# A change to a kernel

A Trainium2 kernel in raw Bass. Each change is traced through the code before it is run; then its result is given, and at the end why.

## The inputs

From the reference program:

~~~python
kernel_name = 'mk_macaron_d1_jaxref_r8_1ec511'
~~~

The reference program's inputs, by name, type and shape:

~~~text
L0_attn_x: float32 [2, 512, 512]
L0_attn_norm_w: float32 [512]
L0_attn_in_proj_w: float32 [18560, 512]
L0_attn_conv_w: float32 [10240, 4]
L0_attn_conv_b: float32 [10240]
L0_attn_dt_bias: float32 [128]
L0_attn_A_log: float32 [128]
L0_attn_Dp: float32 [128]
L0_attn_gnorm_w: float32 [8192]
L0_attn_out_proj_w: float32 [512, 8192]
L0_ffn_A: float32 [8, 16, 512]
L0_ffn_B: float32 [8, 512, 16]
L0_ffn_Wr: float32 [8, 512]
L0_ffn_br: float32 [8]
~~~

## The kernel

This version passes the check below. Parts that the changes do not touch are left out, as marked.

~~~python
from contextlib import ExitStack
import concourse.bass as bass
from concourse import mybir
F32 = mybir.dt.float32
F32R = mybir.dt.float32r
ALU = mybir.AluOpType
ACT = mybir.ActivationFunctionType
AX = mybir.AxisListType
LN_EPS = 1e-5
RMS_EPS = 1e-5
EXP_FLOOR = -128.0
def macaron(nc, x, norm_w, in_proj_w, conv_w, conv_b, dt_bias, A_log, Dp, gnorm_w, out_proj_w,
            ffn_A, ffn_B, ffn_Wr, ffn_br, out):
    P = 128
    NB, S, DM = x.shape
    T = NB * S
    NCH = S // P
# ... lines 18 to 20 left out
    DI = out_proj_w.shape[1]
    HP = DI // H
    CD, TAPS = conv_w.shape
    N = P
    G = (CD - DI) // (2 * N)
    TILES = DI // P
    TPG = TILES // G
    CT_ALL = CD // P
# ... lines 29 to 39 left out
    last_d = nc.dram_tensor("chunk_decay", [2 * NB, H], F32, kind="Internal").ap()
    with ExitStack() as ctx:
        sem = lambda name: ctx.enter_context(nc.semaphore(name))
        ps = lambda name, dt=F32: ctx.enter_context(nc.psum_tensor(name, [P, 2, 512], dt))
        size = nc.sbuf_usable_end - nc.sbuf_base - 160
        ctx.enter_context(nc.sbuf_tensor("arena", [P, size // 4], F32))
# ... lines 46 to 60 left out
        YG, yg_at = put("yg", [P, TPG, T], F32)
        YS, _ = put("yg_split", [P, 2, 2, 4, P], F32R)
        WOh, wo_at = put("wo_hi", [P, TPG, DM], F32R)
        WOl, _ = put("wo_lo", [P, TPG, DM], F32R)
# ... lines 65 to 70 left out
        sg, _ = put("silu_gate", [P, T], F32)
        HC, _ = put("hid_dt", [P, NT, P], F32)
        XD, xd_at = put("hid_dt_decay", [P, NB, NCH - 1, P], F32)
        ST, _ = put("states", [P, NB, NCH - 1, P], F32, at=xd_at)
        CSB, csb_at = put("cs_rows", [P, NT, P], F32)
        LM, lm_at = put("scores", [P, 2, NB, NCH, P], F32)
        WTbc = put("wt_bc", [P, 2, 2, KD, P], F32R, at=lm_at)[0]
        E, _ = put("decay_in", [P, NB, NCH, P], F32)
# ... lines 79 to 87 left out
        EL, _ = put("chunk_decays", [P, NB, 2, H], F32)
        SQ, _ = put("sum_sq", [P, T], F32)
        YQ, _ = put("yg_squared", [P, T], F32)
        ident, _ = put("ident", [P, P], F32)
        causal, _ = put("causal", [P, P], F32)
        cw, _ = put("conv_w", [P, CT_ALL, TAPS], F32)
        cb, _ = put("conv_b", [P, CT_ALL], F32)
        Dc, _ = put("D_col", [P, TILES], F32)
        gw, _ = put("gnorm_col", [P, TILES], F32)
# ... lines 97 to 101 left out
        rg, _ = put("rms_factor", [P, NT], F32)
# ... lines 103 to 113 left out
        MX = (Mixture("_first", yg_at, TPG * T * 4), Mixture("_second", ht_at, 2 * KD * T * 4))
# ... lines 115 to 134 left out
        cwr, _ = put("conv_w_rows", [CT_ALL, P * TAPS], F32, at=at); at += P * TAPS * 4
        cbr, _ = put("conv_b_rows", [CT_ALL, P], F32, at=at); at += P * 4
        gwr, _ = put("gnorm_rows", [TILES, P], F32, at=at); at += P * 4
        Drow, _ = put("D_rows", [P, H], F32, at=at); at += H * 4
        assert at <= wo_at + TPG * DM * 4
        at = wo_at + TPG * DM * 4
# ... lines 141 to 147 left out
        assert at <= wo_at + 2 * TPG * DM * 4
        psR, psP, psX, psD = ps("psR"), ps("psP"), ps("psX"), ps("psD")
        BANKS = {"R": psR, "P": psP, "X": psX, "D": psD}
        def family(tag):
            return ({b: [sem(f"{tag}_full_{b}{i}") for i in range(2)] for b in BANKS},
                    {b: [sem(f"{tag}_free_{b}{i}") for i in range(2)] for b in BANKS})
        o_full, o_free = family("once")
        t_full, t_free = o_full, o_free
        l_full, l_free = family("tail")
        PT = {"R": (1, 1), "P": (3, 3), "X": (3, 2), "D": (1, 1)}
        PL = {"R": (1, 2), "P": (2, 2), "X": (1, 1), "D": (5, 5)}
        Y0, XD0, YS0 = 4, 1, 1
        x_in = [sem(f"x_in{i}") for i in range(2)]; nw_in = sem("norm_w_in"); tab_in = sem("tables_in")
        ffw_in = sem("ffn_weights_in")
        rawh_in = sem("raw_hid_in"); rawg_in = sem("raw_gate_in"); rawo_in = sem("raw_out_in")
        rawb_in = sem("raw_b_in"); rawc_in = sem("raw_c_in")
        cs_in = sem("cs_rows_in"); last_in = sem("chunk_decay_in")
        scratch_out = sem("scratch_written"); y_out = sem("result_written")
        ident_ok = sem("identity_made"); const_ok = sem("constants_made"); pool_link = sem("pool_step")
        dve_link = sem("vector_step")
        ln_var = sem("ln_variance"); ln_fac = sem("ln_factor_made")
        xh_ok = sem("normed_made"); smx_in = sem("score_logits_made"); smx_exp = sem("score_exp_made")
        ls_ok = sem("low_scored_made"); xn_sq = sem("xn_squares_summed")
        h_ok = sem("h_made"); xr_ok = sem("residual_and_normed_added"); h_hi = sem("h_hi_made")
        wd_hi = sem("wt_dt_hi_made"); a_exp = sem("A_exp_made"); dt_act = sem("dt_scalar_step")
        cs_ok = sem("running_sums_made"); tok_ok = sem("dt_made")
        wth_hi = sem("wt_hid_hi_made"); wtg_hi = sem("wt_gate_hi_made"); wtb_hi = sem("wt_bc_hi_made")
        wo_hi = sem("wo_hi_made")
        tap_ok = sem("hid_tap_made"); conv_st = sem("hid_conv_step"); hid_ok = sem("hid_made")
        btap_ok = sem("bc_tap_made"); bconv_st = sem("bc_conv_step"); bc_ok = sem("bc_made")
        dif_ok = sem("exponents_made"); e_ok = sem("decay_in_made"); exp_ok = sem("decay_exp_made")
# ... lines 179 to 185 stand in the diff
            def group(g, last):
                tile(TPG * g, 0, g, first=True, end=False, last=False)
                with e.Fori(1, TPG - 1) as s:
                    tile(TPG * g + s, s, g, first=False, end=False, last=False)
                tile(TPG * g + TPG - 1, TPG - 1, g, first=False, end=not last, last=last)
                tail(g, last)
            with e.Fori(0, G - 1) as g:
                group(g, False)
            group(G - 1, True)
        def apart(e):
            e.nop(nofuse=True)
        ONCE = {}
        seen = {(b, i): 0 for b in BANKS for i in range(2)}
        def use(name, b, i):
            ONCE[name] = (b, i, seen[b, i])
            seen[b, i] += 1
        def ffn_weight_uses(f):
            use(f"A{f}", "R", 0); use(f"Wr{f}", "R", 1); use(f"B{f}", "P", 0)
        def ffn_uses(f):
            for k in range(NT):
                use(f"xT{f}{k}", "R", k % 2); use(f"low{f}{k}", "P", k % 2)
            for i in range(2):
                use(f"lsT{f}{i}", "X", i)
            for k in range(NT):
                use(f"ffn{f}{k}", "D", k % 2)
        use("WdT", "D", 1); use("bcW0", "X", 0); use("bcW1", "X", 1); use("tables", "D", 0)
# ... lines 212 to 216 left out
        for i in range(2):
            use(f"dt{i}", "P", i); use(f"bc0{i}", "D", i); use(f"bc1{i}", "X", i)
# ... lines 219 to 224 left out
        for i in range(2):
            use(f"CB{i}", "D", i); use(f"Bt{i}", "X", i)
        before_loop = dict(seen)
        BASE = {b: [seen[b, i] for i in range(2)] for b in BANKS}
        for b, i in seen:
            seen[b, i] += PT[b][i] * TILES - (2 if b == "P" else 0)
# ... lines 231 to 245 left out
        def bank(name):
            b, i, _ = ONCE[name]
            return BANKS[b][:, i, :]
# ... lines 249 to 255 left out
        def rows(e, dst, first, s):
            e.dma_start(dst[:].rearrange("p a d -> p (a d)"),
                         in_proj_w[bass.ds(first, P), :]).then_inc(s, 16)
        @block.sync
        def _(sp):
            def out_cols(t):
                sp.dma_start(raw_o[:], outw_d[:, :, bass.ds(t * P, P)]).then_inc(rawo_in, 16)
            def cs_rows(head):
                sp.dma_start(CSB[:].rearrange("p c i -> p (c i)"), cs_d[bass.ds(head, 1)].to_broadcast([P, T])
# ... lines 265 to 292 left out
            for b in range(NB):
                for c in range(2):
                    k = b * NCH + c + 1
                    sp.dma_start(last_d[2 * b + c].rearrange("(h a) -> h a", a=1),
                                 dtS[6][:, k:k + 1]).then_inc(scratch_out, 16)
            sp.wait_ge(scratch_out, 16 * (1 + 2 * NB))
            sp.wait_ge(h_ok, NT)
            cs_rows(0)
            sp.dma_start(EL[:].rearrange("p b c h -> p (b c h)"),
                         last_d.rearrange("(a k) h -> a (k h)", a=1).to_broadcast([P, 2 * NB * H])).then_inc(last_in, 16)
# ... lines 303 to 308 left out
            def tile(t, s, g, first, end, last):
                def next_head(h):
                    sp.wait_ge(dif_ok, 4 * t + 2 * h + 2)
                    apart(sp)
                    sp.wait_ge(e_ok, 2 * t + h + 1)
                    apart(sp)
# ... lines 315 to 318 left out
                sp.wait_ge(t_full["X"][0], BASE["X"][0] + 3 * t + 1)
                out_cols(t + 1)
                next_head(1)
                sp.wait_ge(t_full["P"][0], BASE["P"][0] + 3 * t + 3)
                rows(sp, raw_h, HID0 + (t + 3) * P, rawh_in)
                sp.wait_ge(t_full["P"][1], BASE["P"][1] + 3 * t + 3)
                rows(sp, raw_g, (t + 2) * P, rawg_in)
            def tail(g, last):
                if last:
                    sp.wait_ge(t_full["X"][1], BASE["X"][1] + PT["X"][1] * TILES)
                    load_mixture(sp, 1)
                    return
                sp.wait_ge(l_full["D"][1], 5 * g + 3)
                apart(sp)
                sp.wait_ge(l_full["X"][1], g + 1)
# ... lines 334 to 341 left out
        def _(pe):
            def transposes(name, blocks, out_ap=None):
                ready(pe, name)
                dst = bank(name) if out_ap is None else out_ap
# ... lines 346 to 358 left out
            def cb(psum, i):
                for c in range(NCH):
                    k = (i * NCH + c) * P
# ... lines 362 to 364 left out
            def b_tok(psum, i):
                for c in range(NCH):
                    k = (i * NCH + c) * P
# ... lines 368 to 377 left out
            def ffn(f):
                m = MX[f]
                for k in range(NT + 1):
# ... lines 381 to 383 left out
                    if k:
# ... lines 385 to 389 left out
                        for a in range(KD):
                            last = pe.matmul(bank(f"low{f}{j}")[:, 0:HR + FH], m.TT[:, j % 2, a], m.AT[:, a],
# ... lines 392 to 395 left out
                for k in range(NT):
# ... lines 397 to 403 left out
                    pe.matmul(bank(f"ffn{f}{k}"), LST[:, k], BTm[:], start=True, stop=True
                              ).then_inc(o_full["D"][k % 2], 1)
            def first_weights():
# ... lines 407 to 413 left out
                for rows in [cwr[:, k::TAPS] for k in range(TAPS)] + [cbr[:], gwr[:]]:
# ... lines 415 to 417 left out
                mm.then_inc(o_full["D"][0], 1)
# ... lines 419 to 428 left out
            def first(name, wt, b):
                ready(pe, name)
                i = ONCE[name]
                project(bank(name), wt, b).then_inc(o_full[i[0]][i[1]], 1)
            freed(pe, "WdT")
            freed(pe, "bcW0")
            for b in range(NB):
                for k in range(NCH * b, NCH * (b + 1)):
# ... lines 437 to 440 left out
            for b in range(NB):
                first(f"bc1{b}", WTf[1], b)
            freed(pe, "hW0")
            for b in range(NB):
# ... lines 445 to 452 left out
            for i in range(2):
                pe.wait_ge(bc_ok, 4)
                ready(pe, f"CB{i}")
                cb(bank(f"CB{i}"), i).then_inc(o_full["D"][i], 1)
                ready(pe, f"Bt{i}")
                b_tok(bank(f"Bt{i}"), i).then_inc(o_full["X"][i], 1)
# ... lines 459 to 461 left out
            def tile(t, s, g, first, end, last):
                def fill(b, i, k):
                    pe.wait_ge(t_free[b][i], BASE[b][i] + PT[b][i] * t + k)
                for b in range(NB):
                    pe.wait_ge(hid_ok, 2 * t + b + 1)
                    fill("R", b, 0)
                    for c in range(NCH):
                        k = (b * NCH + c) * P
# ... lines 470 to 481 left out
                fill("X", 0, 0)
                for a in range(KD):
                    mm = pe.transpose(psX[:, 0, a * P:(a + 1) * P], raw_o[:, a], ident[:])
                mm.then_inc(t_full["X"][0], 1)
# ... lines 486 to 489 left out
                for b in (1, 0):
                    pe.wait_ge(xd_ok, XD0 + 2 * t + b + 1)
                    fill("X", b, 1 - b)
                    for c in range(NCH - 1):
                        mm = pe.matmul(psX[:, b, c * P:(c + 1) * P], BTok[:, b * NCH + c], XD[:, b, c],
                                       start=True, stop=True)
                    mm.then_inc(t_full["X"][b], 1)
# ... lines 497 to 499 left out
                for b in range(NB):
                    fill("D", b, 0)
                    for h in range(2):
                        pe.wait_ge(m_ok[h], 2 * t + b + 1)
                    for c in range(NCH):
                        for h in range(2):
                            rows = slice(h * HP, (h + 1) * HP)
                            mm = pe.matmul(psD[rows, b, c * P:(c + 1) * P], HC[:, b * NCH + c, rows],
                                           LM[:, h, b, c], start=True, stop=True)
                    mm.then_inc(t_full["D"][b], 1)
# ... lines 510 to 523 left out
                for b in range(NB):
                    fill("X", b, 2 - b)
                    if b == 0:
                        fill("X", 1, 1)
                    for c in range(NCH - 1):
                        k = (b * NCH + c + 1) * P
                        mm = pe.matmul(psX[:, b, c * P:(c + 1) * P], ST[:, b, c], CT[:, k:k + P],
                                       start=True, stop=True)
                    mm.then_inc(t_full["X"][b], 1)
            def tail(g, last):
                def ended(b, i):
                    pe.wait_ge(t_free[b][i], BASE[b][i] + PT[b][i] * TPG * (g + 1) - (2 if last and b == "P" else 0))
                def d_use(m):
                    return m // 2 + (1 if m >= 4 and not last else 0)
                def share(m, hf):
                    if hf == 0:
                        if m < 2:
                            ended("D", m)
                        else:
                            pe.wait_ge(l_free["D"][m % 2], 5 * g + d_use(m))
                    pe.wait_ge(ys_ok, YS0 + 2 * NT * g + 2 * m + hf + 1)
                    n = 0
                    for j in range(4):
                        kt = 4 * hf + j
                        for y, w in ((YS[:, hf, 0, j], WOh), (YS[:, hf, 0, j], WOl), (YS[:, hf, 1, j], WOh)):
                            mm = pe.matmul(psD[:, m % 2], y, w[:, kt], start=(hf == 0 and n == 0),
                                           stop=(hf == 1 and n == 11))
                            n += 1
                    mm.then_inc(l_full["D"][m % 2] if hf else ys_used, 1)
                def b_or_c(q, b):
                    if q == 0:
                        if b == 0:
                            pe.wait_ge(l_free["R"][0], g + 1)
                        ended("P", b)
                    else:
                        if b == 0:
                            pe.wait_ge(l_free["R"][1], 2 * g + 1)
                        pe.wait_ge(l_free["P"][b], 2 * g + 1)
                    project(psP[:, b], WTbc[:, q], b).then_inc(l_full["P"][b], 1)
# ... lines 563 to 569 stand in the diff
                ended("X", 0)
                share(0, 0)
                if last:
                    share(0, 1)
                    squares()
                else:
                    for b in range(NB):
                        b_or_c(0, b)
                    share(0, 1)
                    b_or_c(1, 0)
                    squares()
                    b_or_c(1, 1)
                for m in range(1, NT):
                    if m == 4 and not last:
                        pe.wait_ge(bc_ok, 4 * (g + 2))
                        pe.wait_ge(l_free["D"][0], 5 * g + 2)
                        cb(psD[:, 0], 0).then_inc(l_full["D"][0], 1)
                        for i in range(2):
                            ended("X", i)
                            b_tok(psX[:, i], i).then_inc(l_full["X"][i], 1)
                        pe.wait_ge(l_free["D"][1], 5 * g + 2)
                        cb(psD[:, 1], 1).then_inc(l_full["D"][1], 1)
# ... lines 592 to 596 left out
                if not last:
                    for b, i in (("X", 0), ("X", 1), ("P", 0), ("P", 1), ("R", 0), ("R", 1)):
                        pe.wait_ge(l_free[b][i], PL[b][i] * (g + 1))
            every(pe, tile, tail)
            pe.wait_ge(l_free["D"][0], 5 * (G - 1) + 4)
            pe.wait_ge(l_free["D"][1], 5 * (G - 1) + 4)
            ffn(1)
        @block.scalar
        def _(act):
            def tap(dst, src, ct, looped=False):
                if looped:
                    apart(act)
                return act.activation(dst, src, ACT.Identity, scale=cw[:, bass.ds(ct, 1), TAPS - 1],
                                      bias=cb[:, bass.ds(ct, 1)])
# ... lines 611 to 614 left out
            def ffn_weights(f):
                m = MX[f]
                full(act, f"A{f}")
                act.activation(m.AT[:, :, 0:HR], bank(f"A{f}").rearrange("p (a c) -> p a c", a=KD), ACT.Copy
                               ).then_inc(free_sem(f"A{f}"), 1)
                full(act, f"Wr{f}")
                act.activation(m.AT[:, :, HR:], bank(f"Wr{f}")[:, 0:KD * FH].rearrange("p (a c) -> p a c", a=KD),
                               ACT.Copy).then_inc(free_sem(f"Wr{f}"), 1)
                full(act, f"B{f}")
                act.activation(BTm[:], bank(f"B{f}"), ACT.Copy).then_inc(free_sem(f"B{f}"), 1)
            def hi(name, wt, made):
                full(act, name)
                act.activation(flat(wt[:, 0]), bank(name), ACT.Copy).then_inc(made, 1)
            def ffn(f):
# ... lines 629 to 631 left out
                for k in range(NT):
# ... lines 633 to 635 left out
                    act.activation(flat(MX[f].TT[:, k % 2]), bank(f"xT{f}{k}"), ACT.Copy
# ... lines 637 to 644 left out
                for i in range(2):
                    full(act, f"lsT{f}{i}")
                    act.activation(flat(LST[:, 4 * i:4 * i + 4]), bank(f"lsT{f}{i}"),
# ... lines 648 to 659 left out
            for k in range(NT):
                full(act, f"hT{k}")
                act.activation(HTh[:, :, k * P:(k + 1) * P], bank(f"hT{k}").rearrange("p (a c) -> p a c", a=KD),
                               ACT.Copy).then_inc(h_hi, 1)
            act.wait_ge(tab_in, 16 * 6)
            freed(act, "tables")
# ... lines 666 to 672 left out
            def first_taps(q, b):
                full(act, f"bc{q}{b}")
                bc_taps(q, b, bank(f"bc{q}{b}"), TILES + G * q, False)
            first_taps(0, 0)
            for b in range(NB):
# ... lines 678 to 685 left out
            for b in range(NB):
# ... lines 687 to 693 left out
            for b in range(NB):
                full(act, f"h{b}")
                tap(hidT[:, b * S:(b + 1) * S], bank(f"h{b}"), 0).then_inc(tap_ok, 1)
            for name, dst in (("dttok", dtk), ("cstok", ctk), ("dctok", dck)):
                for i in range(2):
                    full(act, f"{name}{i}")
                    act.activation(dst[:, 4 * i:4 * i + 4], bank(f"{name}{i}").rearrange("p (c h) -> p c h", c=4),
                                   ACT.Copy).then_inc(free_sem(f"{name}{i}"), 1)
            for q in range(2):
                for b in range(NB):
                    freed(act, f"bc{q}{b}")
                    bc_silu(q, b)
            for b in range(NB):
# ... lines 707 to 710 left out
            act.wait_ge(scratch_out, 16 * (1 + 2 * NB))
            def share_hi(g, m, hf, last):
                if m and hf == 0:
                    act.wait_ge(ys_used, NT * g + m)
                if m and hf == 1:
                    k = (m - 1) // 2 + (1 if m - 1 >= 4 and not last else 0)
                    act.wait_ge(l_full["D"][(m - 1) % 2], 5 * g + k + 1)
                act.activation(YS[:, hf, 0], YG[:, 4 * hf:4 * hf + 4, m * P:(m + 1) * P], ACT.Copy
                               ).then_inc(ys_hi, 1)
            def tile(t, s, g, first, end, last):
                act.wait_ge(hid_ok, 2 * t + 2)
                act.wait_ge(ys_ok, YS0 + 2 * NT * g)
                apart(act)
                act.activation(YG[:, bass.ds(s, 1), :].rearrange("p a t -> p (a t)"), hidT[:], ACT.Copy,
                               scale=Dc[:, bass.ds(t, 1)]).then_inc(dh_ok, 1)
                def tap_next(b):
                    if not last:
                        act.wait_ge(dh_ok, t + 1)
                        act.wait_ge(t_full["R"][b], BASE["R"][b] + t + 1)
                        act.wait_ge(t_full["P"][b], BASE["P"][b] + 3 * t + 1)
                        tap(hidT[:, b * S:(b + 1) * S], psP[:, b], t + 1, True).then_inc(tap_ok, 1)
                def decay_exp(h, b):
                    act.wait_ge(dif_ok, 4 * t + 2 * h + b + 1)
# ... lines 734 to 740 stand in the diff
                gk = 0 if last else 1
                def gate(b):
                    act.wait_ge(t_full["P"][b], BASE["P"][b] + 3 * t + gk + 1)
                    act.activation(sg[:, b * S:(b + 1) * S], psP[:, b], ACT.Silu).then_inc(t_free["P"][b], 1)
                decay_exp(0, 0)
                tap_next(0)
                act.wait_ge(t_full["X"][0], BASE["X"][0] + 3 * t + 1)
                apart(act)
                act.activation(WOh[:, bass.ds(s, 1), :].rearrange("p a t -> p (a t)"), psX[:, 0], ACT.Copy,
                               scale=gw[:, bass.ds(t, 1)]).then_inc(wo_hi, 1)
                decay_in(0)
                tap_next(1)
                decay_exp(0, 1)
                decay_in(1)
                decay_exp(1, 0)
# ... lines 756 to 762 stand in the diff
                    for b in range(NB):
                        act.wait_ge(t_free["P"][b], BASE["P"][b] + 3 * t + 1)
                        act.activation(hidT[:, b * S:(b + 1) * S], hidT[:, b * S:(b + 1) * S], ACT.Silu
                                       ).then_inc(hid_ok, 1)
                if not last:
                    act.wait_ge(t_full["P"][0], BASE["P"][0] + 3 * t + 3)
                    act.activation(flat(WTh[:, 0]), psP[:, 0], ACT.Copy).then_inc(wth_hi, 1)
                    act.wait_ge(t_full["P"][1], BASE["P"][1] + 3 * t + 3)
                    act.activation(flat(WTg[:, 0]), psP[:, 1], ACT.Copy).then_inc(wtg_hi, 1)
            def tail(g, last):
                def taps(q, b):
                    act.wait_ge(l_full["P"][b], 2 * g + q + 1)
                    bc_taps(q, b, psP[:, b], TILES + G * q + g + 1, True)
                def silus(q):
                    for b in range(NB):
                        act.wait_ge(l_free["P"][b], 2 * g + q + 1)
                        bc_silu(q, b)
                if not last:
                    act.wait_ge(t_full["D"][1], BASE["D"][1] + TPG * (g + 1))
# ... lines 782 to 788 stand in the diff
                share_hi(g, 1, 0, last)
                if not last:
                    taps(0, 1)
                    act.wait_ge(t_full["X"][1], BASE["X"][1] + 2 * TPG * (g + 1))
                    taps(1, 0)
                share_hi(g, 1, 1, last)
                if not last:
                    taps(1, 1)
                if not last:
                    silus(0)
                    silus(1)
                for m in range(2, NT):
                    share_hi(g, m, 0, last)
                    share_hi(g, m, 1, last)
                    if m == 4 and last:
# ... lines 804 to 809 stand in the diff
            def link(ins):
                steps[0] += 1
                ins.then_inc(dve_link, 1)
                dve.wait_ge(dve_link, steps[0])
            def stats(k):
                return dve.bn_stats(bst[:, k], XR[:, k])
            def variance(i):
                h4 = slice(4 * i, 4 * i + 4)
                for k in range(4 * i, 4 * i + 4):
                    last = dve.bn_aggr(bag[:, k], bst[:, k])
                link(last)
                dve.tensor_scalar(rv[:, h4], bag[:, h4, 1], LN_EPS, None, ALU.add).then_inc(ln_var, 1)
            def normed(n, i):
                dve.wait_ge(ln_fac, (0, 2, 6)[n] + i + 1)
                for k in range(4 * i, 4 * i + 4):
                    dve.tensor_scalar(MX[n // 2].XH[:, k], XR[:, k], bag[:, k, 0:1], rs[:, k:k + 1], ALU.subtract,
                                      ALU.mult).then_inc(xh_ok, 1)
            def split_lo(dst, src, hi, done):
                dve.tensor_tensor(dst.rearrange("p a c -> p (a c)"), src,
                                  hi.rearrange("p a c -> p (a c)").bitcast(F32), ALU.subtract).then_inc(done, 1)
            def lo(name, wt, made, n):
                full(dve, name)
                dve.wait_ge(made, n)
                split_lo(wt[:, 1], bank(name), wt[:, 0], free_sem(name))
            def tables_out():
                full(dve, "tables")
                n = TAPS * CT_ALL
                dve.tensor_copy(cw[:].rearrange("p t k -> p k t"), bank("tables")[:, 0:n].rearrange("p (k t) -> p k t", k=TAPS))
                for dst in (cb, gw):
                    last = dve.tensor_copy(dst[:], bank("tables")[:, n:n + dst.shape[1]])
                    n += dst.shape[1]
                for h in range(2):
                    last = dve.tensor_copy(Dc[h * HP:(h + 1) * HP, :], Drow[h * HP:(h + 1) * HP, h::2])
                last.then_inc(free_sem("tables"), 1)
            def ffn(f):
                def low_out(k):
                    full(dve, f"low{f}{k}")
                    dve.tensor_copy(low[:, k], bank(f"low{f}{k}")[:, 0:HR + FH]).then_inc(free_sem(f"low{f}{k}"), 1)
                def logits(i):
                    h4 = slice(4 * i, 4 * i + 4)
                    for k in (4 * i + 2, 4 * i + 3):
                        freed(dve, f"low{f}{k}")
                    dve.wait_ge(ffw_in, 16 * (3 + KD) * (f + 1))
                    link(dve.tensor_tensor(lg[:, h4], low[:, h4, HR:], brb[:].unsqueeze(1).to_broadcast([P, 4, FH]),
                                           ALU.add))
                    link(dve.tensor_reduce(mx[:, h4], lg[:, h4], AX.X, ALU.max))
                    dve.tensor_tensor(lg[:, h4], lg[:, h4], mx[:, h4].unsqueeze(2).to_broadcast([P, 4, FH]),
                                      ALU.subtract).then_inc(smx_in, 1)
                def scored(i):
                    h4 = slice(4 * i, 4 * i + 4)
                    dve.wait_ge(smx_exp, 2 * f + i + 1)
                    link(dve.tensor_reduce(sm[:, h4], pe_[:, h4], AX.X, ALU.add))
                    link(dve.reciprocal(mx[:, h4], sm[:, h4]))
                    link(dve.scalar_tensor_tensor(out=pw[:, h4], in0=pe_[:, h4], scalar=FFN_SCALE,
                                                  in1=mx[:, h4].unsqueeze(2).to_broadcast([P, 4, FH]),
                                                  op0=ALU.mult, op1=ALU.mult))
                    for k in range(4 * i, 4 * i + 4):
                        last = dve.tensor_tensor(LS[:, k].rearrange("p (h r) -> p h r", h=FH),
                                                 low[:, k, 0:HR].rearrange("p (h r) -> p h r", h=FH),
                                                 pw[:, k].unsqueeze(2).to_broadcast([P, FH, FR]), ALU.mult)
# ... lines 870 to 884 left out
                for k in range(NT + 1):
                    if k < NT:
                        full(dve, f"ffn{f}{k}")
                        dve.tensor_tensor(XR[:, k], XR[:, k], bank(f"ffn{f}{k}"), ALU.add
# ... lines 889 to 899 left out
            def conv_tap(step, n, dst, src, ct, done, d):
                if d > 1:
                    dve.wait_ge(step, n + d - 1)
                dve.scalar_tensor_tensor(out=dst[:, d:S], in0=src[:, 0:S - d],
                                         scalar=cw[:, bass.ds(ct, 1), TAPS - 1 - d], in1=dst[:, d:S],
                                         op0=ALU.mult, op1=ALU.add
                                         ).then_inc(done if d == TAPS - 1 else step, 1)
            def conv(step, n, dst, src, ct, done):
                for d in range(1, TAPS):
# ... lines 909 to 919 left out
            def mean_sq(i):
                h4 = slice(4 * i, 4 * i + 4)
                dve.wait_ge(xn_sq, 4 * i + 4)
                dve.tensor_scalar(rv[:, h4], s2[:, h4], 1.0 / DM, RMS_EPS, ALU.mult, ALU.add).then_inc(ln_var, 1)
# ... lines 924 to 929 left out
            freed(dve, "tables")
            for k in range(NT + 2):
                if k < NT:
                    dve.wait_ge(ln_fac, 5 + k // 4)
                    dve.wait_ge(xh_ok, NT + 4 * (k // 4 + 1))
                    dve.scalar_tensor_tensor(out=HN[:, k], in0=MX[0].XH[:, k], scalar=rs[:, k:k + 1], in1=nwB[:],
                                             op0=ALU.mult, op1=ALU.mult).then_inc(h_ok, 1)
                if k >= 2:
# ... lines 938 to 940 left out
                    dve.tensor_tensor(HTl[:, :, j * P:(j + 1) * P], bank(f"hT{j}").rearrange("p (a c) -> p a c", a=KD),
                                      HTh[:, :, j * P:(j + 1) * P].bitcast(F32), ALU.subtract
                                      ).then_inc(free_sem(f"hT{j}"), 1)
            def dt_biased(b):
                full(dve, f"dt{b}")
                dve.tensor_scalar(dtS[0][:, b * S:(b + 1) * S], bank(f"dt{b}"), dtb[:], None, ALU.add
                                  ).then_inc(free_sem(f"dt{b}"), 1)
            def bc_conv_first(q, b):
                dve.wait_ge(btap_ok, 2 * q + b + 1)
                conv(bconv_st, 2 * (2 * q + b), (BT, CT)[q][:, b * S:(b + 1) * S], bank(f"bc{q}{b}"),
                     TILES + G * q, free_sem(f"bc{q}{b}"))
# ... lines 952 to 960 left out
            link(dve.tensor_scalar(negA[:], negA[:], -1.0, None, ALU.mult))
            for b in range(NB):
                freed(dve, f"dt{b}")
            dve.scalar_tensor_tensor(out=dtS[2][:], in0=dtS[0][:], scalar=0.0, in1=dtS[4][:], op0=ALU.max,
                                     op1=ALU.add).then_inc(tok_ok, 1)
            dve.wait_ge(tok_ok, 1)
            link(dve.tensor_scalar(dtS[1][:], dtS[2][:], negA[:], EXP_FLOOR, ALU.mult, ALU.max))
            dve.tensor_tensor_scan(dtS[4][:], dtS[6][:], dtS[1][:], 0.0, ALU.mult, ALU.add).then_inc(cs_ok, 1)
            for q, b in ((0, 1), (1, 0), (1, 1)):
                bc_conv_first(q, b)
            for b in range(NB):
                dve.wait_ge(tap_ok, b + 1)
                conv(conv_st, 2 * b, hidT[:, b * S:(b + 1) * S], bank(f"h{b}"), 0, free_sem(f"h{b}"))
            def mask_cb(psum, i, done):
                dve.tensor_tensor(GM[:, 4 * i:4 * i + 4], psum.rearrange("p (c i) -> p c i", c=NCH),
                                  causal[:].unsqueeze(1).to_broadcast([P, NCH, P]), ALU.mult).then_inc(done, 1)
            def copy_b(psum, i, done):
                dve.tensor_copy(BTok[:, 4 * i:4 * i + 4], psum.rearrange("p (c i) -> p c i", c=NCH)
                                ).then_inc(done, 1)
            dve.wait_ge(const_ok, 1)
            for i in range(2):
                full(dve, f"CB{i}")
                mask_cb(bank(f"CB{i}"), i, free_sem(f"CB{i}"))
                full(dve, f"Bt{i}")
                copy_b(bank(f"Bt{i}"), i, free_sem(f"Bt{i}"))
# ... lines 986 to 989 left out
            def share_lo(g, m, hf):
                dve.wait_ge(ys_hi, 2 * NT * g + 2 * m + hf + 1)
                dve.tensor_tensor(YS[:, hf, 1], YG[:, 4 * hf:4 * hf + 4, m * P:(m + 1) * P],
                                  YS[:, hf, 0].bitcast(F32), ALU.subtract).then_inc(ys_ok, 1)
            def tile(t, s, g, first, end, last):
                def exponents(h, b, chunks=range(NCH)):
                    if b == 0:
                        dve.wait_ge(cs_in, 16 * (2 * t + h + 1))
                    for c in chunks:
                        k = b * NCH + c
                        last_i = dve.tensor_scalar(LM[:, h, b, c], CSB[:, k], ctk[:, k, bass.ds(2 * t + h, 1)], 0.0,
                                                   ALU.subtract, ALU.min)
                    if c == NCH - 1:
                        last_i.then_inc(dif_ok, 1)
                def conv_next(b, d):
                    if not last:
                        if d == 1:
                            dve.wait_ge(tap_ok, 2 * t + b + 3)
                        conv_tap(conv_st, 4 * t + 4 + 2 * b, hidT[:, b * S:(b + 1) * S], psP[:, b], t + 1,
                                 t_free["P"][b], d)
                def score(b):
                    dve.wait_ge(exp_ok, 4 * t + b + 3)
                    dve.tensor_tensor(LM[:, 1, b], LM[:, 1, b], GM[:, b * NCH:(b + 1) * NCH], ALU.mult
                                      ).then_inc(m_ok[1], 1)
                for b in range(NB):
                    dve.wait_ge(t_full["D"][b], BASE["D"][b] + t)
# ... lines 1016 to 1018 left out
                for b in range(NB):
                    dve.wait_ge(t_full["R"][b], BASE["R"][b] + t + 1)
                    ch = slice(b * NCH, (b + 1) * NCH)
                    dve.tensor_tensor(by_head(HC[:, ch]), by_head(psR[:, b].rearrange("p (c i) -> p c i", c=NCH)),
                                      dtk[:, ch, bass.ds(2 * t, 2)].unsqueeze(3).to_broadcast([P, NCH, 2, HP]),
                                      ALU.mult).then_inc(t_free["R"][b], 1)
                exponents(0, 1, range(NCH - 1))
                conv_next(0, 1)
                dve.wait_ge(wo_hi, t + 1)
                dve.scalar_tensor_tensor(out=WOl[:, bass.ds(s, 1), :].rearrange("p a t -> p (a t)"), in0=psX[:, 0],
                                         scalar=gw[:, bass.ds(t, 1)],
                                         in1=WOh[:, bass.ds(s, 1), :].rearrange("p a t -> p (a t)").bitcast(F32),
                                         op0=ALU.mult, op1=ALU.subtract).then_inc(t_free["X"][0], 1)
                conv_next(0, 2)
                exponents(0, 1, [NCH - 1])
                conv_next(0, 3)
                halves = lambda a: a.rearrange("p b (h q) -> p b h q", h=2)
                def decayed(c):
                    dve.wait_ge(st_step, 4 * t + 2 * c - 1)
                    dve.tensor_tensor(halves(ST[:, :, c]), halves(ST[:, :, c - 1]),
                                      EL[:, :, c - 1, bass.ds(2 * t, 2)].unsqueeze(3).to_broadcast([P, NB, 2, HP]),
                                      ALU.mult).then_inc(st_step, 1)
                conv_next(1, 1)
                dve.wait_ge(t_full["X"][0], BASE["X"][0] + 3 * t + 2)
                dve.wait_ge(t_full["X"][1], BASE["X"][1] + 2 * t + 1)
# ... lines 1044 to 1051 left out
                dve.tensor_tensor(ST[:, :, 1], ST[:, :, 1], psX[:, :, P:2 * P], ALU.add).then_inc(st_step, 1)
# ... lines 1053 to 1055 left out
                for b in range(NB):
                    dve.tensor_tensor(ST[:, b, 2], ST[:, b, 2], psX[:, b, 2 * P:3 * P], ALU.add
                                      ).then_inc(t_free["X"][b], 1)
# ... lines 1059 to 1061 left out
                for b in range(NB):
                    dve.wait_ge(t_full["D"][b], BASE["D"][b] + t + 1)
                    y = YG[:, bass.ds(s, 1), b * S:(b + 1) * S].rearrange("p a t -> p (a t)")
                    dve.tensor_tensor(y, y, psD[:, b], ALU.add).then_inc(t_free["D"][b], 1)
                if not last:
                    for w, made, n, b in ((WTh, wth_hi, t + 3, 0), (WTg, wtg_hi, t + 2, 1)):
                        dve.wait_ge(made, n)
                        split_lo(w[:, 1], psP[:, b], w[:, 0], t_free["P"][b])
                for b in range(NB):
                    dve.wait_ge(t_full["X"][b], BASE["X"][b] + PT["X"][b] * t + 3 - b)
                    dve.wait_ge(e_ok, 2 * t + 2)
                    dve.tensor_tensor(E[:, b, 1:NCH], E[:, b, 1:NCH],
                                      psX[:, b, 0:(NCH - 1) * P].rearrange("p (c i) -> p c i", c=NCH - 1), ALU.mult
                                      ).then_inc(t_free["X"][b], 1)
            def tail(g, last):
                def bc_conv(q, b):
                    dve.wait_ge(btap_ok, 4 * (g + 1) + 2 * q + b + 1)
                    for d in range(1, TAPS):
                        conv_tap(bconv_st, 8 * (g + 1) + 2 * (2 * q + b), (BT, CT)[q][:, b * S:(b + 1) * S],
                                 psP[:, b], TILES + G * q + g + 1, l_free["P"][b], d)
                def mean_squares():
                    k = PL["R"][1] * g + (1 if last else 2)
                    dve.wait_ge(l_full["R"][1], k)
                    dve.tensor_scalar(vs[:], psR[:, 1, 0:NT], float(G) / DI, RMS_EPS, ALU.mult, ALU.add
                                      ).then_inc(l_free["R"][1], 1)
                def add(m):
                    k = m // 2 + (1 if m >= 4 and not last else 0)
                    dve.wait_ge(l_full["D"][m % 2], 5 * g + k + 1)
                    dve.scalar_tensor_tensor(out=XR[:, m], in0=psD[:, m % 2], scalar=rg[:, m:m + 1], in1=XR[:, m],
                                             op0=ALU.mult, op1=ALU.add).then_inc(l_free["D"][m % 2], 1)
                def added(m):
                    dve.wait_ge(l_free["D"][m % 2], 5 * g + m // 2 + 1)
                if not last:
# ... lines 1095 to 1100 stand in the diff
                share_lo(g, 1, 0)
                if not last:
                    bc_conv(0, 1)
                    bc_conv(1, 0)
                share_lo(g, 1, 1)
                mean_squares()
                if not last:
                    bc_conv(1, 1)
                dve.wait_ge(r_ok, g + 1)
                add(0)
                for m in range(2, NT):
                    share_lo(g, m, 0)
                    add(m - 1)
                    share_lo(g, m, 1)
                    if last:
                        added(m - 2)
                        stat = stats(m - 2)
                        if m == 5:
                            link(stat)
                            variance(0)
                        if m == 6:
                            normed(2, 0)
                    if m == 4 and not last:
                        dve.wait_ge(l_full["D"][0], 5 * g + 3)
                        mask_cb(psD[:, 0], 0, l_free["D"][0])
                        for i in range(2):
                            dve.wait_ge(l_full["X"][i], g + 1)
                            copy_b(psX[:, i], i, l_free["X"][i])
                        dve.wait_ge(l_full["D"][1], 5 * g + 3)
                        mask_cb(psD[:, 1], 1, l_free["D"][1])
                add(NT - 1)
# ... lines 1132 to 1141 left out
        def _(pool):
            steps = [0]
            def link(ins):
                steps[0] += 1
                ins.then_inc(pool_link, 1)
                pool.wait_ge(pool_link, steps[0])
            link(pool.memset(ident[:], 0.0))
            pool.affine_select(out=ident[:], in_=ident[:], compare_op=ALU.not_equal, fill=1.0, base=0,
                               pattern=[[-1, P]], channel_multiplier=1).then_inc(ident_ok, 1)
            link(pool.memset(half[:], -0.5))
            def inv_sqrt(dst, src, n, var, made):
                pool.wait_ge(var, n)
                pool.tensor_tensor(dst, src, half[:, 0:dst.shape[1]], ALU.pow).then_inc(made, 1)
            def ln_factor(n):
                h4 = slice(4 * (n % 2), 4 * (n % 2) + 4)
                inv_sqrt(rs[:, h4], rv[:, h4], n + 1, ln_var, ln_fac)
            ln_factor(0)
            ln_factor(1)
            pool.memset(ones[:], 1.0)
            link(pool.memset(causal[:], 1.0))
            link(pool.affine_select(out=causal[:], in_=causal[:], compare_op=ALU.is_ge, fill=0.0, base=0,
                                    pattern=[[1, P]], channel_multiplier=-1))
# ... lines 1164 to 1170 stand in the diff
                ln_factor(n)
# ... lines 1172 to 1202 stand in the diff
                    apart(pool)
                    ch = slice(b * NCH, b * NCH + NCH - 1)
                    by_head = lambda a: a.rearrange("p c (h q) -> p c h q", h=2)
                    pool.tensor_tensor(by_head(XD[:, b]), by_head(HC[:, ch]),
# ... lines 1207 to 1213 stand in the diff
                    pool.tensor_tensor(LM[:, 0, b], LM[:, 0, b], GM[:, b * NCH:(b + 1) * NCH], ALU.mult
                                       ).then_inc(m_ok[0], 1)
                if not first:
# ... lines 1217 to 1224 stand in the diff
                inv_sqrt(rg[:], vs[:], k, l_free["R"][1], r_ok)
                apart(pool)
                pool.memset(SQ[:], 0.0).then_inc(sq_zero, 1)
            every(pool, tile, tail)
            ln_factor(6)
            ln_factor(7)
_ORDER = ["x", "norm_w", "in_proj_w", "conv_w", "conv_b", "dt_bias", "A_log", "Dp", "gnorm_w", "out_proj_w",
          "A", "B", "Wr", "br"]
def kernel(L0_attn_x, L0_attn_norm_w, L0_attn_in_proj_w, L0_attn_conv_w, L0_attn_conv_b, L0_attn_dt_bias,
           L0_attn_A_log, L0_attn_Dp, L0_attn_gnorm_w, L0_attn_out_proj_w, L0_ffn_A, L0_ffn_B, L0_ffn_Wr,
           L0_ffn_br):
    import numpy as np
    import concourse.bacc as bacc
    from concourse.bass_utils import run_bass_kernel_spmd
    given = [L0_attn_x, L0_attn_norm_w, L0_attn_in_proj_w, L0_attn_conv_w, L0_attn_conv_b, L0_attn_dt_bias,
             L0_attn_A_log, L0_attn_Dp, L0_attn_gnorm_w, L0_attn_out_proj_w, L0_ffn_A, L0_ffn_B, L0_ffn_Wr,
             L0_ffn_br]
    nc = bacc.Bacc("TRN2", target_bir_lowering=False, num_devices=1)
    arrays, args = {}, []
    for name, a in zip(_ORDER, given):
        a = np.ascontiguousarray(a)
# ... lines 1246 to 1251 left out
~~~

## The check

Each version is built for the chip and then run in the instruction-level simulator with its race detector on. The run must end, and the outputs must be finite and agree with the reference within bounds. A version can fail by a data race, a semaphore race, a deadlock, NaN or inf, wrong values, a read of memory that it has not written, or a refusal by the build. The simulator fills memory that was never written with NaN and refuses most reads of bytes that still belong to an earlier tile. The race detector takes semaphore waits and drains, with what follows from them, as order. Queue order serves between TensorE's matmuls and transposes, except in the row-tile case below; on another engine it does not order a compute instruction's write after an earlier compute instruction's read, whatever the distance. It also counts as data races, when nothing orders them, two engines on one PSUM bank and 32-partition quadrant, reads included; two matmuls from different row tiles of one tiling mode into one bank and quadrant; and two Pool instructions in which different Q7 cores both read or both write the same 16 partitions, the cores being counted from each operand's start partition. A wait on an engine's compute instruction covers its earlier compute instructions. Most reads of SBUF or PSUM bytes last written under another tensor's name are refused, padding included.

## Change 1, to the kernel above

~~~diff
--- before.py
+++ after.py
@@ -179,7 +179,7 @@
         m_ok = [sem(f"scores_made_head{h}") for h in range(2)]
         xd_ok = sem("hid_dt_decay_made"); st_step = sem("state_step")
         dh_ok = sem("D_hid_made")
-        pool_y = sem("y_step"); r_ok = sem("rms_factor_made"); sq_zero = sem("sum_sq_cleared")
+        y_step = sem("y_step"); r_ok = sem("rms_factor_made"); sq_zero = sem("sum_sq_cleared")
         ys_hi = sem("ys_hi_made"); ys_ok = sem("ys_made"); ys_used = sem("ys_first_half_used")
         block = ctx.enter_context(nc.Block())
         def every(e, tile, tail):
@@ -563,7 +563,7 @@
                 def squares():
                     if last:
                         ended("R", 1)
-                    pe.wait_ge(pool_y, Y0 + 4 * TPG * (g + 1))
+                    pe.wait_ge(y_step, Y0 + 4 * TPG * (g + 1))
                     for k in range(NT):
                         mm = pe.matmul(psR[:, 1, k:k + 1], SQ[:, k * P:(k + 1) * P], ones[:], start=True, stop=True)
                     mm.then_inc(l_full["R"][1], 1)
@@ -734,7 +734,7 @@
                     act.activation(flat(LM[:, h, b]), flat(LM[:, h, b]), ACT.Exp).then_inc(exp_ok, 1)
                 def decay_in(h):
                     act.wait_ge(cs_in, 16 * (2 * t + h + 1))
-                    act.wait_ge(pool_y, Y0 + 4 * t - 3)
+                    act.wait_ge(y_step, Y0 + 4 * t - 3)
                     rows = slice(h * HP, (h + 1) * HP)
                     cs = CSB[rows].rearrange("p (b c) i -> p b c i", b=NB)
                     act.activation(E[rows, :, 1:NCH], cs[:, :, 1:NCH], ACT.Exp).then_inc(e_ok, 1)
@@ -756,7 +756,7 @@
                 decay_exp(1, 1)
                 if end or last:
                     share_hi(g, 0, 0, last)
-                act.wait_ge(pool_y, Y0 + 4 * t - 2)
+                act.wait_ge(y_step, Y0 + 4 * t - 2)
                 gate(0)
                 gate(1)
                 if not last:
@@ -782,7 +782,7 @@
                     for i in range(2):
                         act.wait_ge(l_full["R"][i], PL["R"][i] * g + 1)
                         act.activation(flat(WTbc[:, i, 0]), psR[:, i], ACT.Copy).then_inc(wtb_hi, 1)
-                act.wait_ge(pool_y, Y0 + 4 * TPG * (g + 1) - 2)
+                act.wait_ge(y_step, Y0 + 4 * TPG * (g + 1) - 2)
                 share_hi(g, 0, 1, last)
                 if not last:
                     taps(0, 0)
@@ -804,6 +804,20 @@
                         ffn_weights(1)
             every(act, tile, tail)
             ffn(1)
+        def state_part(e, t, s):
+            y4 = YG[:, bass.ds(s, 1), :].rearrange("p a (b c i) -> p (a b) c i", b=NB, c=NCH)
+            for b in range(NB):
+                e.wait_ge(t_free["X"][b], BASE["X"][b] + PT["X"][b] * (t + 1))
+                e.wait_ge(t_free["D"][b], BASE["D"][b] + t + 1)
+            apart(e)
+            e.tensor_tensor(y4[:, :, 1:NCH], y4[:, :, 1:NCH], E[:, :, 1:NCH], ALU.add).then_inc(y_step, 1)
+        def gated(e, t, s, last):
+            y = YG[:, bass.ds(s, 1), :].rearrange("p a t -> p (a t)")
+            for b in range(NB):
+                e.wait_ge(t_free["P"][b], BASE["P"][b] + 3 * t + (1 if last else 2))
+            e.wait_ge(y_step, Y0 + 4 * t + 1)
+            apart(e)
+            e.tensor_tensor(y, y, sg[:], ALU.mult).then_inc(y_step, 1)
         @block.vector
         def _(dve):
             steps = [0]
@@ -1095,6 +1109,9 @@
                     for q in range(2):
                         dve.wait_ge(wtb_hi, 2 * g + q + 3)
                         split_lo(WTbc[:, q, 1], psR[:, q], WTbc[:, q, 0], l_free["R"][q])
+                else:
+                    state_part(dve, TILES - 1, TPG - 1)
+                    gated(dve, TILES - 1, TPG - 1, True)
                 share_lo(g, 0, 1)
                 if not last:
                     bc_conv(0, 0)
@@ -1164,7 +1181,7 @@
             pool.memset(SQ[:], 0.0).then_inc(sq_zero, 1)
             pool.wait_ge(sq_zero, 1)
             for k in range(Y0):
-                pool.memset(rg[:, k:k + 1], 1.0).then_inc(pool_y, 1)
+                pool.memset(rg[:, k:k + 1], 1.0).then_inc(y_step, 1)
             pool.memset(rg[:, Y0:Y0 + 1], 1.0).then_inc(xd_ok, 1)
             pool.memset(vs[:], 1.0).then_inc(const_ok, 1)
             for n in range(2, 6):
@@ -1172,31 +1189,17 @@
             pool.wait_ge(xh_ok, 2 * NT)
             for k in range(NT):
                 pool.tensor_tensor(XR[:, k], XR[:, k], MX[0].XH[:, k], ALU.add).then_inc(xr_ok, 1)
-            def state_part(t, s):
-                y4 = YG[:, bass.ds(s, 1), :].rearrange("p a (b c i) -> p (a b) c i", b=NB, c=NCH)
-                for b in range(NB):
-                    pool.wait_ge(t_free["X"][b], BASE["X"][b] + PT["X"][b] * (t + 1))
-                    pool.wait_ge(t_free["D"][b], BASE["D"][b] + t + 1)
-                apart(pool)
-                pool.tensor_tensor(y4[:, :, 1:NCH], y4[:, :, 1:NCH], E[:, :, 1:NCH], ALU.add).then_inc(pool_y, 1)
-            def gated(t, s, last):
-                y = YG[:, bass.ds(s, 1), :].rearrange("p a t -> p (a t)")
-                for b in range(NB):
-                    pool.wait_ge(t_free["P"][b], BASE["P"][b] + 3 * t + (1 if last else 2))
-                pool.wait_ge(pool_y, Y0 + 4 * t + 1)
-                apart(pool)
-                pool.tensor_tensor(y, y, sg[:], ALU.mult).then_inc(pool_y, 1)
             def squared(t, s, g):
                 y = YG[:, bass.ds(s, 1), :].rearrange("p a t -> p (a t)")
-                pool.wait_ge(pool_y, Y0 + 4 * t + 2)
+                pool.wait_ge(y_step, Y0 + 4 * t + 2)
                 apart(pool)
-                pool.tensor_tensor(YQ[:], y, y, ALU.mult).then_inc(pool_y, 1)
-                pool.wait_ge(pool_y, Y0 + 4 * t + 3)
+                pool.tensor_tensor(YQ[:], y, y, ALU.mult).then_inc(y_step, 1)
+                pool.wait_ge(y_step, Y0 + 4 * t + 3)
                 pool.wait_ge(sq_zero, g + 1)
-                pool.tensor_tensor(SQ[:], SQ[:], YQ[:], ALU.add).then_inc(pool_y, 1)
+                pool.tensor_tensor(SQ[:], SQ[:], YQ[:], ALU.add).then_inc(y_step, 1)
             def tile(t, s, g, first, end, last):
                 if not first:
-                    state_part(t - 1, s - 1)
+                    state_part(pool, t - 1, s - 1)
                 for b in range(NB):
                     pool.wait_ge(t_full["X"][b], BASE["X"][b] + PT["X"][b] * t)
                     pool.wait_ge(t_free["R"][b], BASE["R"][b] + t + 1)
@@ -1207,7 +1210,7 @@
                                        dck[:, ch, bass.ds(2 * t, 2)].unsqueeze(3).to_broadcast([P, NCH - 1, 2, HP]),
                                        ALU.mult).then_inc(xd_ok, 1)
                 if not first:
-                    gated(t - 1, s - 1, False)
+                    gated(pool, t - 1, s - 1, False)
                 for b in range(NB):
                     pool.wait_ge(exp_ok, 4 * t + b + 1)
                     apart(pool)
@@ -1217,8 +1220,9 @@
                     squared(t - 1, s - 1, g)
             def tail(g, last):
                 t = TPG * g + TPG - 1
-                state_part(t, TPG - 1)
-                gated(t, TPG - 1, last)
+                if not last:
+                    state_part(pool, t, TPG - 1)
+                    gated(pool, t, TPG - 1, False)
                 squared(t, TPG - 1, g)
                 k = PL["R"][1] * g + (1 if last else 2)
                 pool.wait_ge(l_full["R"][1], k)
~~~

### Trace

1. The hunks, in order.
 - Semaphore: `pool_y` becomes `y_step`, the same semaphore under a new Python name.
 - PE `squares()`: renamed wait at `Y0 + 4 * TPG * (g + 1)`.
 - ACT: renamed waits in `decay_in` (`Y0+4t-3`), before `gate` (`Y0+4t-2`) and in the tail (`Y0+4*TPG*(g+1)-2`).
 - `state_part` and `gated` move out of the Pool block and take an engine `e`. They touch YG, E, sg and `y_step`.
 - DVE tail: a new `else` branch runs both for tile TILES-1, YG slot TPG-1.
 - Pool: the Y0 seeding increments and `squared` are renamed; tile calls pass `pool`; the tail skips both steps when `last`.

2. Names and operands. Both functions are defined before `@block.vector`, inside the scope that holds `t_free`, `BASE`, `YG`, `E`, `sg` and `apart`. `TILES - 1` and `TPG - 1` are Python integers, as `every` already passes for the last group's end tile. An add and a multiply over fp32 SBUF operands suit VectorE. Both inputs span all 128 partitions, so they start in one quadrant. No buffer grows. This closes.

3. Does the removed Pool block take a needed wait away? In the last tail Pool now goes straight to `squared(t, TPG - 1, g)`, whose `pool.wait_ge(y_step, Y0 + 4 * t + 2)` stands for the finished gate product. YG slot TPG-1 is then read after DVE's second increment, provided that the count means what it says.

4. Who writes the operands of the moved add? With t = TILES-1, `t_free["X"]` must reach `BASE + 3(t+1)` for bank 0 and `BASE + 2(t+1)` for bank 1. Bank 0 is freed by WOl, the state addition and the E product, three per tile; bank 1 by the last two. `t_free["D"]` at `BASE + t + 1` is the `y + psD` addition. All of these are DVE completions with a wait in front, so same-engine reads of YG and E are ordered by semaphore. ACT's earlier exponentials into E precede the E product through `e_ok`.

5. Who writes sg? `gated(dve, t, TPG-1, True)` waits for `t_free["P"][b] >= BASE + 3t + 1`. In the last tile `gk` is 0 and ACT's `gate` gives that one increment per bank. ACT reaches `gate` after `share_hi(g, 0, 0, last)`, which has no `ys_used` wait at m = 0, and after `y_step >= Y0+4t-2`. That value belongs to Pool's `gated(t-1)`. DVE therefore does not wait on anything that waits on it.

6. Counting `y_step`. Each tile u gives four: `state_part` to `Y0+4u+1`, `gated` to `+2`, YQ to `+3`, SQ to `+4`. For u = 0, Pool makes 5, 6, 7, 8 from Y0 = 4. For a middle u it makes all four on one queue, each later step waiting for the preceding value. For u = t = TILES-1, DVE now makes `Y0+4t+1` and `+2`, and Pool makes `+3` and `+4`. The total is unchanged, so PE's final `Y0 + 4*TPG*G` still arrives.

7. Is DVE's first increment ordered after Pool's last two for tile t-1? Pool's order within tile t is `state_part(pool, t-1)`, the XD products, `gated(pool, t-1)`, the score products with `.then_inc(m_ok[0], 1)`, and only then `squared(t - 1, s - 1, g)`. That last one takes the count to `Y0+4t-1` (YQ) and `Y0+4t` (SQ). In the old code `state_part(t)` came later on the Pool queue than both, and a Pool wait for `Y0+4t-1` lay between.

8. DVE's path to its increment. `state_part(dve, ...)` has no `y_step` wait; its waits are the four on `t_free` X and D. The D addition needs `t_full["D"]`, hence PE's `pe.wait_ge(m_ok[h], 2 * t + b + 1)`, hence Pool's score products of tile t. Those are issued before `squared(t-1)`. A wait on them covers Pool's earlier instructions, not the two later ones.

9. Could another path carry it? Some tile lines on PE and DVE are left out, but the rename shows every former `pool_y` line. ACT's strongest wait before `gate` is `Y0+4t-2`, one short of YQ. ACT's tail wait `Y0+4t+2` comes after the DVE steps. PE's `squares` also waits later. After the scores, Pool's only increments before the tail are the two `y_step` ones, and `sq_zero` rises only at the tail's end. No ordering reaches DVE from `squared(t-1)`.

10. What follows, with numbers. Let B = Y0+4t. When Pool's `gated(t-1)` completes, the count is B-2. Pool issues YQ, which would make B-1, and then waits `pool.wait_ge(y_step, Y0 + 4 * (t-1) + 3)`, which is B-1. If DVE's `state_part` increments first, the count is B-1 with YQ unfinished, and the SQ addition may start on stale YQ. So a wait can be met by either of two engines' increments.

11. Does the later DVE wait `Y0+4t+1` = B+1 mend this? It needs all three of YQ, SQ and DVE's own increment, so `gated` is well ordered. It comes after the exposed increment and does nothing for Pool's B-1 wait.

12. YG data. Pool's `squared(t-1)` reads slot TPG-2 while DVE writes slot TPG-1, so those are disjoint. `share_lo(g, 0, 1)` waits for `ys_hi`, which ACT raises after `y_step >= B+2`. With all parts counted, that means both DVE steps are complete.

13. Weighing. Rename, operands, progress and sg all close. The remaining fault is that DVE's `.then_inc(y_step, 1)` for the last tile is unordered with Pool's wait for B-1 and with Pool's YQ increment. It stands in the program's order whatever the timing. The YQ read race or wrong sums would need an unlucky schedule and descend from it. The forecast is a semaphore race.

Verdict before the run: it fails with a semaphore race (chance of passing: 9 in 100).

### Result

The version failed with a semaphore race.

~~~text
SemaphoreRace: DVE (I-5186) increments semaphore 183:y_step from 256 to 257 and is not ordered after Pool (I-5811)'s wait for it >= 255, which can be met by Pool (I-5809) (incremented it to 255) and also by this update: on hardware the wait may pass after either.
~~~

## Trying a fix

Step 10 found this fault: with B = 256, t = 63, DVE's 257 comes from `state_part`, and Pool's wait for 255 stands in `squared(t - 1, s - 1, g)`. DVE must first wait for 256, Pool's SQ increment. One wait ahead of the last-tile call supplies it.

~~~diff
--- before.py
+++ after.py
@@ -1111,4 +1111,5 @@
                         split_lo(WTbc[:, q, 1], psR[:, q], WTbc[:, q, 0], l_free["R"][q])
                 else:
+                    dve.wait_ge(y_step, Y0 + 4 * (TILES - 1))
                     state_part(dve, TILES - 1, TPG - 1)
                     gated(dve, TILES - 1, TPG - 1, True)
~~~

Only Pool makes the first 256 increments, so the new wait puts 257 after Pool's wait for 255 and after every increment that the earlier Pool and ACT waits count. Pool's 259 already follows its wait for 258, which includes both DVE steps. A deadlock is the new risk, but Pool reaches `squared` of tile 62 from work that DVE issued before the tail. A hidden race through left-out lines keeps some doubt. Chance of passing: 88 in 100.

The patched version passed the check.

The run confirms that the added wait removes the race without a deadlock; the patched version was not run on a chip. It cures the fault and leaves both moved steps on DVE. The cause's "DVE must first wait for 256" is too strong: a wait for 255 would already put DVE's increment after YQ, the last one that Pool's wait counts. Waiting for 256 also gives up any overlap of DVE's state addition with Pool's SQ addition.

## Why change 1 failed

The race detector's rule is this: an increment that a wait for at least a count does not include, but that could also meet it in place of one it counts, must be ordered after that wait, or after the increments that the wait counts. Before the change Pool's own queue supplied this, since the last tile's `state_part` stood behind the wait in `squared`.

What a chip would do is unclear, since the failing version was not run on one. The early wait would let the SQ addition start before YQ's completion, but each Q7 core reads back partitions it wrote itself. The Trainium skill's GPSIMD page warns of stale reads across different cores, which is not the case here.

The trace in hindsight. The forecast was right. Steps 7 to 10 decided it: the latest Pool work that DVE's path waits for is the score products that raise `m_ok`, ahead of `squared(t-1)`, so the wait for B-1 has two possible sources. Step 9 met left-out PE and DVE tile lines and leaned on the rename exposing every former `pool_y` line; the message confirms that nothing ordered the pair. Whether YQ can be read stale on hardware, as step 10 says it may, stays open. Step 13 named no independent second fault, and the patched version showed none.

To carry over. When a step that increments a counting semaphore moves to another engine, check every wait for at least a count on it, on any engine, that does not include its increment: if the increment could also meet the wait in place of one it counts, it must be ordered after the wait, or after the increments which the wait counts. The old engine's queue may have supplied that order.
